# A change to a kernel

A Trainium2 kernel in raw Bass. Each change is traced through the code before it is run; then its result is given, and at the end why.

## The inputs

From the reference program:

~~~python
kernel_name = 'mk_dlrm_tower_d1_rec_r8_ea4f64'
~~~

The reference program's inputs, by name, type and shape:

~~~text
dense_ctx: float32 [1024, 16]
ids: int32 [1024, 32]
tbl_0: float32 [1000, 16]
tbl_1: float32 [12500, 16]
tbl_2: float32 [125000, 16]
tbl_3: float32 [12500, 16]
tbl_4: float32 [125000, 16]
tbl_5: float32 [1250, 16]
tbl_6: float32 [1000, 16]
tbl_7: float32 [1000, 16]
tbl_8: float32 [1250, 16]
tbl_9: float32 [125000, 16]
tbl_10: float32 [1000, 16]
tbl_11: float32 [12500, 16]
tbl_12: float32 [125000, 16]
tbl_13: float32 [125000, 16]
tbl_14: float32 [1000, 16]
tbl_15: float32 [1250, 16]
tbl_16: float32 [125000, 16]
tbl_17: float32 [12500, 16]
tbl_18: float32 [125000, 16]
tbl_19: float32 [12500, 16]
tbl_20: float32 [1000, 16]
tbl_21: float32 [12500, 16]
tbl_22: float32 [125000, 16]
tbl_23: float32 [125000, 16]
tbl_24: float32 [125000, 16]
tbl_25: float32 [1000, 16]
tbl_26: float32 [125000, 16]
tbl_27: float32 [1000, 16]
tbl_28: float32 [1250, 16]
tbl_29: float32 [1000, 16]
tbl_30: float32 [125000, 16]
tbl_31: float32 [12500, 16]
W_top1: float32 [208, 512]
b_top1: float32 [512]
W_top2: float32 [512, 256]
b_top2: float32 [256]
W_top3: float32 [256, 1]
L0_rec_W0: float32 [32, 32, 64]
L0_rec_W1: float32 [32, 64, 64]
L0_rec_W2: float32 [32, 64, 64]
~~~

## The kernel

This version passes the check below. Lines that stand in the diff are not repeated here, as marked.

~~~python
from contextlib import ExitStack
import concourse.bass as bass
from concourse import mybir
F32 = mybir.dt.float32
I32 = mybir.dt.int32
U32 = mybir.dt.uint32
ALU = mybir.AluOpType
RELU = mybir.ActivationFunctionType.Relu
SQUARE = mybir.ActivationFunctionType.Square
AX_X = mybir.AxisListType.X
B, M, D = 1024, 32, 16
K = 64
Q = 4
CHUNK = 512
PAIR = 2 * CHUNK
NP = B * D // PAIR
BP = PAIR // D
BC = CHUNK // D
GPP = BP // Q
T = M // Q
ST = 4
XT = 2
QB = 2
RING = 4
POOL_RING = 2
# ... lines 26 to 31 stand in the diff
for _p in range(2, NP):
    SLOTS += [(1, _p), (2, _p - 1)]
SLOTS += [(2, NP - 1)]
NS = len(SLOTS)
SLOT_OF = {s: i for i, s in enumerate(SLOTS)}
def v0_units(i):
    return 3 if i >= POOL_FROM else 4
# ... lines 39 to 56 stand in the diff
            return ctx.enter_context(nc.sbuf_tensor(name, shape, dt))
        def pb(name, shape):
            return ctx.enter_context(nc.psum_tensor(name, shape, F32))
        def sem(name):
            return ctx.enter_context(nc.semaphore(name))
        x0_dram = nc.dram_tensor("x0_scratch", [NP, 2 * M, PAIR], F32).ap()
        ids_sb = sb("ids_sb", [128, NP * GPP], I32)
        lim_sb = sb("lim_sb", [128, 2])
        rows_sb = sb("rows_sb", [128, NP * GPP], U32)
        gath = [sb(f"gath{i}", [128, GPP, D]) for i in range(2)]
# ... lines 67 to 82 stand in the diff
        wt3_sb = sb("wt3_sb", [128, F2 // 128])
        state = [sb(f"state{l}", [128, CHUNK]) for l in range(3)]
        z_sb = [sb(f"z{l}_sb", [128, NP, BC]) for l in range(3)]
# ... lines 86 to 91 stand in the diff
        wt2_sb = m_rep[:, spare + 2, :].rearrange("p (c f) -> p c f", f=F2)
        wt1a = m_rep[:, spare + 3, 0:F1]
        wt1b = m_rep[0:K + NCTX, spare + 3, F1:2 * F1]
        h1 = prod[:, 0:2, :, :].rearrange("p a b c -> p (a b) c")
        h2 = prod[:, 2, :, :]
        y_sb = prod[0:1, 3, 0, :]
        rep = [pb(f"rep{v}", [128, PAIR]) for v in range(2)]
        acc1 = pb("acc1", [128, CHUNK])
        acc2 = pb("acc2", [128, CHUNK])
        pair_sum = pb("pair_sum", [128, PAIR])
        acc0 = pair_sum[:, 0:CHUNK]
        acc_of = [acc0, acc1, acc2]
# ... lines 104 to 109 stand in the diff
        rows_ready = sem("rows_ready")
# ... lines 111 to 128 stand in the diff
        xb_ready = sem("xb_ready")
        unit_ready = sem("unit_ready")
        unit_used = sem("unit_used")
        pool_ready = sem("pool_ready")
        pool_used = sem("pool_used")
        state_ready = [sem(f"state_ready{l}") for l in range(3)]
        z_ready = [sem(f"z_ready{l}") for l in range(3)]
        z_in = [sem(f"z_in{i}") for i in range(2)]
        top_ready = sem("top_ready")
        top_read = sem("top_read")
        y_ready = sem("y_ready")
        out_done = sem("out_done")
        def after(eng, s, count):
            if count > 0:
                eng.wait_ge(s, count)
        def m_tiles(p, t, n):
            first = p % M_BUFS * T + t
            return m_rep[:, first:first + n, :]
# ... lines 147 to 156 stand in the diff
                eng.wait_ge(pool_ready, POOL_AT[("u", i)] + 1)
        block = ctx.enter_context(nc.Block())
        @block.sync
        def _(sp):
# ... lines 161 to 185 stand in the diff
                    for q in range(Q):
                        m = T * q + 2 * j
                        rows = x0_dram[p, m:m + 1, :]
                        src = bass.AP(rows.tensor, rows.offset, [[0, M], [1, 2 * PAIR]])
                        dst = m_tiles(p, 2 * j, 2)[M * q:M * q + M]
                        sp.dma_start(dst, src).then_inc(m_in[p % M_BUFS][j], 16)
            slot_read(sp, SLOT_OF[(2, NP - 3)])
            for src, dst in ((wt1[0:2 * K, :], wt1a), (wt1[2 * K:3 * K + NCTX, :], wt1b), (wt2, wt2_sb), (wt3, wt3_sb[:, :]),
                             (bt1, b1_sb[:, :]), (bt2, b2_sb[:, :]), (dense, z2c[K:K + NCTX, :])):
                sp.dma_start(dst, src).then_inc(top_in, 16)
            for half in range(2):
                ps = slice(NP // 2 * half, NP // 2 * half + NP // 2)
                for l, dst in ((0, z01[0:K, :]), (1, z01[K:2 * K, :]), (2, z2c[0:K, :])):
                    sp.wait_ge(z_ready[l], ps.stop)
                    v = dst.rearrange("k (p a b) -> k p a b", a=2, b=BC)
                    for a in range(2):
                        sp.dma_start(v[:, ps, a, :], z_sb[l][K * a:K * a + K, ps, :]).then_inc(z_in[half], 16)
            sp.wait_ge(y_ready, Q)
            sp.dma_start(out.rearrange("b one -> one b"), y_sb).then_inc(out_done, 16)
            sp.wait_ge(out_done, 16)
        @block.gpsimd
        def _(pool):
            def gather(first, count):
# ... lines 209 to 219 stand in the diff
                else:
                    pool.wait_ge(pool_used, at - POOL_RING + 1)
# ... lines 222 to 228 stand in the diff
                m_loaded(pool, p, T // 2 - 1)
                pool.wait_ge(xb_ready, i - POOL_FROM + 1)
                product(POOL_AT[("u", i)], m_tiles(p, T - 2, 2), xb[i % 2])
            pool.wait_ge(rows_ready, 1)
# ... lines 233 to 243 stand in the diff
            for i in range(POOL_FROM, NS):
                l, p = SLOTS[i]
                if l == 1:
                    unit(i)
                    gather(ahead, 4)
                    if p + 1 < NP:
                        layer0_product(p + 1)
                    gather(ahead + 4, 2)
                    ahead += 6
                else:
                    gather(ahead, 5)
                    unit(i)
                    gather(ahead + 5, 5)
                    ahead += 10
        @block.vector
        def _(dve):
            dve.wait_ge(ids_in, 32)
            nc.vector.tensor_scalar(rows_sb[:, :], ids_sb[:, :], lim_sb[:, 0:1], lim_sb[:, 1:2],
                                    ALU.min, ALU.add).then_inc(rows_ready, 1)
            dve.wait_ge(w0_in, 5 * 16)
# ... lines 264 to 276 stand in the diff
                                        ALU.mult).then_inc(unit_ready, 1)
            def sum_d(l, p):
# ... lines 279 to 295 stand in the diff
                    dve.wait_ge(rep0_ready, i + 1)
                for n, (v, u) in enumerate(order(i)):
                    if (v, u) == (1, 0):
# ... lines 299 to 306 stand in the diff
                        sum_d(1, p - 1)
                    if (v, u) == (1, 0) and l == 2 and 0 < p < NP - 2:
                        sum_d(0, p + 2)
                    if (v, u) == (1, 1) and l == 2 and p > 0:
                        sum_d(2, p - 1)
                    if (v, u) == (1, 1) and i == NS - 1:
                        sum_d(1, NP - 1)
            sum_d(2, NP - 1)
            dve.wait_ge(top_ready, 2 * (F1 + F2) // 128 + 1)
            for j in range(2, Q):
                nc.vector.tensor_copy(y_sb[:, B // Q * j:B // Q * j + B // Q],
                                      top[0][M * j:M * j + 1, 0:B // Q]).then_inc(y_ready, 1)
# ... lines 319 to 326 stand in the diff
                if l < 2 and p > 0:
                    act.wait_ge(rep1_ready, SLOT_OF[(l + 1, p - 1)] + 1)
                nc.scalar.activation(state[l][:, :], acc_of[l][:, :], RELU).then_inc(state_ready[l], 1)
            def relu_slot(i):
                act.wait_ge(unit_used, UNIT_BASE[i + 1])
                if i >= POOL_FROM:
                    act.wait_ge(pool_used, POOL_AT[("u", i)] + 1)
                relu_state(*SLOTS[i])
            def relu0(p):
# ... lines 336 to 348 stand in the diff
                for a in range(chunks):
                    for q in range(Q):
                        last = nc.scalar.copy(rep[v][M * q:M * q + M, CHUNK * a:CHUNK * a + CHUNK],
                                              state[l - 1][K * a + M * v:K * a + M * v + M, :])
                last.then_inc(rep1_ready if v else rep0_ready, 1)
            def copy_xb(i):
                if i < POOL_FROM:
                    return
                act.wait_ge(rep0_ready, i + 1)
# ... lines 358 to 383 stand in the diff
                    square(nxt, 0)
                if i > 3 and l == 2 and p + 2 < NP:
                    relu0(p + 2)
                at_once = 3 < i < NS - 1 and SLOTS[i + 1] == (2, SLOTS[i - 1][1])
# ... lines 388 to 395 stand in the diff
                if i > 1 and i != 3 and not at_once:
                    relu_slot(i - 1)
            relu_slot(NS - 1)
            act.wait_ge(top_in, 7 * 16)
            g = 0
            for half in range(2):
                for mt in range(F1 // 128):
                    act.wait_ge(top_ready, g + 1)
                    nc.scalar.activation(h1[:, mt, CHUNK * half:CHUNK * half + CHUNK], top[g % 4], RELU,
                                         bias=b1_sb[:, mt:mt + 1]).then_inc(top_read, 1)
                    g += 1
            for half in range(2):
                for mt in range(F2 // 128):
                    act.wait_ge(top_ready, g + 1)
                    nc.scalar.activation(h2[:, mt, CHUNK * half:CHUNK * half + CHUNK], top[g % 4], RELU,
                                         bias=b2_sb[:, mt:mt + 1]).then_inc(top_read, 1)
                    g += 1
            act.wait_ge(top_ready, g + 1)
            for j in range(2):
                nc.scalar.copy(y_sb[:, B // Q * j:B // Q * j + B // Q],
# ... lines 416 to 452 stand in the diff
                        last = nc.tensor.matmul(acc[K * a:K * a + K, :], w, src[:, k, CHUNK * a:CHUNK * a + CHUNK],
# ... lines 454 to 467 stand in the diff
                acc, w = acc_of[l], w_sb[l]
                pooled = i >= POOL_FROM
                after(pe, state_ready[l], p)
                for n, (v, u) in enumerate(order(i)):
                    pe.wait_ge(unit_ready, base + n + 1)
                    unit(acc, prod[:, (base + n) % RING], [w[:, v, 2 * u + k, :] for k in range(2)],
# ... lines 474 to 491 stand in the diff
                pe.wait_ge(z_in[half], 6 * 16)
                cols = slice(CHUNK * half, CHUNK * half + CHUNK)
                for mt in range(F1 // 128):
                    f = slice(128 * mt, 128 * mt + 128)
                    after(pe, top_read, g - 3)
                    nc.tensor.matmul(top[g % 4], wt1a[:, f], z01[:, cols], start=True, stop=False)
                    nc.tensor.matmul(top[g % 4], wt1b[:, f], z2c[:, cols], start=False, stop=True).then_inc(top_ready, 1)
                    g += 1
            for half in range(2):
                cols = slice(CHUNK * half, CHUNK * half + CHUNK)
                for mt in range(F2 // 128):
                    pe.wait_ge(top_read, max(g - 3, (half + 1) * (F1 // 128)))
                    for kt in range(F1 // 128):
                        last = nc.tensor.matmul(top[g % 4], wt2_sb[:, kt, 128 * mt:128 * mt + 128], h1[:, kt, cols],
                                                start=kt == 0, stop=kt == F1 // 128 - 1)
                    last.then_inc(top_ready, 1)
                    g += 1
            pe.wait_ge(top_read, g)
            for kt in range(F2 // 128):
                for j in range(Q):
                    last = nc.tensor.matmul(top[0][M * j:M * j + 1, 0:B // Q], wt3_sb[:, kt:kt + 1],
                                            h2[:, kt, B // Q * j:B // Q * j + B // Q],
                                            start=kt == 0, stop=kt == F2 // 128 - 1)
            last.then_inc(top_ready, 1)
def kernel(**inputs):
    import numpy as np
    import concourse.bacc as bacc
    from concourse.bass_utils import run_bass_kernel_spmd
    nc = bacc.Bacc("TRN2", target_bir_lowering=False, num_devices=1)
    tbls = [np.asarray(inputs[f"tbl_{f}"]) for f in range(M)]
    sizes = np.array([t.shape[0] for t in tbls])
    firsts = np.concatenate([[0], np.cumsum(sizes)[:-1]])
    w0 = np.asarray(inputs["L0_rec_W0"])
    k = np.arange(1, M // 2 + 1).reshape(ST, 1, Q) + np.zeros((1, M, 1), int)
    m = np.arange(M).reshape(1, M, 1) + np.zeros((ST, 1, Q), int)
    pm, ph = m.ravel(), (m + k).ravel() % M
    twice = (k.ravel() < M // 2).astype(np.float32)[:, None]
    def by_pair(a):
        return a.reshape(ST, 128, K).transpose(1, 0, 2)
# ... lines 531 to 537 stand in the diff
        return np.asarray(v).reshape(n, 128).T
    ids = np.asarray(inputs["ids"]).reshape(NP, Q, GPP, M).transpose(1, 3, 0, 2).reshape(128, -1)
    args = {
        "ids": ids,
        "limits": np.tile(np.stack([sizes - 1, firsts], 1).astype(np.float32), (Q, 1)),
# ... lines 543 to 551 stand in the diff
        "bt1": by_column(inputs["b_top1"], F1 // 128),
        "wt2": np.asarray(inputs["W_top2"]).reshape(F1 // 128, 128, F2).transpose(1, 0, 2),
        "bt2": by_column(inputs["b_top2"], F2 // 128),
        "wt3": by_column(inputs["W_top3"], F2 // 128),
        "dense": np.asarray(inputs["dense_ctx"]).T,
    }
    arrays, aps = {}, []
    for name, a in args.items():
        a = np.ascontiguousarray(a)
        arrays[f"in_{name}"] = a
        aps.append(nc.dram_tensor(f"in_{name}", a.shape, mybir.dt.from_np(a.dtype), kind="ExternalInput").ap())
    aps.append(nc.dram_tensor("out_y", (B, 1), F32, kind="ExternalOutput").ap())
    build(nc, *aps)
    r = run_bass_kernel_spmd(nc, [arrays], core_ids=[0])
    return r.results[0]["out_y"]
~~~

## The check

Each version is built for the chip and then run in the instruction-level simulator with its race detector on. The run must end, and the outputs must be finite and agree with the reference within bounds. A version can fail by a data race, a semaphore race, a deadlock, NaN or inf, wrong values, a read of memory that it has not written, or a refusal by the build. The simulator fills memory that was never written with NaN and refuses most reads of bytes that still belong to an earlier tile.

## Change 1, to the kernel above

~~~diff
--- before.py
+++ after.py
@@ -26,6 +26,9 @@
 M_BUFS = 3
 POOL_FROM = 3
 FIRST_RUN = 24
+WARM_FROM = 10
+WARM = 5
+EARLY = 2
 F1, F2 = 512, 256
 NCTX = 16
 SLOTS = [(1, 0), (2, 0), (1, 1)]
@@ -39,18 +42,20 @@
 UNIT_BASE = [0]
 for _i in range(NS):
     UNIT_BASE.append(UNIT_BASE[-1] + v0_units(_i) + 4)
+def sums_to(p):
+    return ST * (min(p, EARLY) - 1) + QB * max(p - EARLY, 0) if p > 0 else 0
 SUMS_AT = (0, 3)
 def order(i):
     if i == 0:
-        return [(0, 0), (0, 1), (1, 0), (1, 1), (0, 2), (1, 2), (0, 3), (1, 3)]
+        return [(v, u) for u in range(4) for v in range(2)]
     return [(0, u) for u in range(v0_units(i))] + [(1, u) for u in range(4)]
-POOL_SEQ = [("x", 2)]
+POOL_SEQ = [("x", p) for p in range(EARLY, 3)]
 for _i in range(POOL_FROM, NS):
     POOL_SEQ.append(("u", _i))
     if SLOTS[_i][0] == 1 and SLOTS[_i][1] + 1 < NP:
         POOL_SEQ.append(("x", SLOTS[_i][1] + 1))
 POOL_AT = {s: i for i, s in enumerate(POOL_SEQ)}
-def build(nc, ids, limits, tables, wa, wb, wd, sel, selt, w1, w2, wt1, bt1, wt2, bt2, wt3, dense, out):
+def build(nc, ids, limits, tables, wa, wb, wd, sel, early, copies, w1, w2, wt1, bt1, wt2, bt2, wt3, dense, out):
     ctx = ExitStack()
     with ctx:
         def sb(name, shape, dt=F32):
@@ -67,16 +72,15 @@
         x0c = [sb(f"x0c{i}", [2 * M, CHUNK]) for i in range(2)]
         x_rep = sb("x_rep", [128, PAIR])
         x_rot = sb("x_rot", [128, XT, PAIR])
-        xsq = sb("xsq", [2 * M, CHUNK])
+        xsq = sb("xsq", [128, CHUNK])
         sums_sq = sb("sums_sq", [128, QB, PAIR])
         m_rep = sb("m_rep", [128, M_BUFS * T, PAIR])
         wa_sb = sb("wa_sb", [128, ST, K])
         wb_sb = sb("wb_sb", [128, ST, K])
         w0_sb = sb("w0_sb", [128, ST, K])
-        wd_sb = sb("wd_sb", [2 * M, K])
-        wdiag_sb = sb("wdiag_sb", [2 * M, K])
-        sel_sb = sb("sel_sb", [2 * M, QB, 128])
-        selt_sb = sb("selt_sb", [128, QB, 2 * M])
+        wd_sb = sb("wd_sb", [128, K])
+        wdiag_sb = sb("wdiag_sb", [128, K])
+        sel_sb = sb("sel_sb", [128, QB, 128])
         w_sb = [None, sb("w1_sb", [128, 2, T, K]), sb("w2_sb", [128, 2, T, K])]
         b1_sb = sb("b1_sb", [128, F1 // 128])
         b2_sb = sb("b2_sb", [128, F2 // 128])
@@ -86,6 +90,12 @@
         xb = [sb(f"xb{i}", [128, PAIR]) for i in range(2)]
         prod = sb("prod", [128, RING, 2, PAIR])
         prod_pool = sb("prod_pool", [128, POOL_RING, 2, PAIR])
+        early_sb = xb[0][:, 0:(XT + ST) * 128]
+        sel0_sb = early_sb[:, 0:XT * 128].rearrange("p (t n) -> p t n", n=128)
+        selt_sb = early_sb[:, XT * 128:(XT + ST) * 128].rearrange("p (t n) -> p t n", n=128)
+        half_sb = xb[0][:, (XT + ST) * 128:(XT + ST) * 128 + XT * K].rearrange("p (t k) -> p t k", k=K)
+        wdiag0_sb = xb[0][:, PAIR - K:PAIR]
+        copies_sb = xb[1][:, 0:2 * 128].rearrange("p (v n) -> p v n", n=128)
         spare = (NP - 3) % M_BUFS * T
         z01 = m_rep[:, spare, :]
         z2c = m_rep[0:K + NCTX, spare + 1, :]
@@ -104,6 +114,7 @@
         top = [rep[0][:, 0:CHUNK], rep[0][:, CHUNK:PAIR], rep[1][:, 0:CHUNK], rep[1][:, CHUNK:PAIR]]
         ids_in = sem("ids_in")
         w0_in = sem("w0_in")
+        copies_in = sem("copies_in")
         w1_in = sem("w1_in")
         w2_in = sem("w2_in")
         top_in = sem("top_in")
@@ -111,18 +122,19 @@
         w0_summed = sem("w0_summed")
         w0_ready = sem("w0_ready")
         diag_summed = sem("diag_summed")
+        diag_taken = sem("diag_taken")
         diag_ready = sem("diag_ready")
         gathered = [sem(f"gathered{i}") for i in range(2)]
+        first_gathered = sem("first_gathered")
         x0_stored = sem("x0_stored")
         x0c_in = [sem(f"x0c_in{i}") for i in range(2)]
         x_in = sem("x_in")
         m_in = [[sem(f"m_in{i}_{j}") for j in range(T // 2)] for i in range(M_BUFS)]
         sums_ready = sem("sums_ready")
         sq_ready = sem("sq_ready")
-        sq_used = sem("sq_used")
+        first_sums = sem("first_sums")
+        first_sq = sem("first_sq")
         xsq_ready = sem("xsq_ready")
-        first_x = sem("first_x")
-        first_rep = sem("first_rep")
         l0_done = sem("l0_done")
         rep0_ready = sem("rep0_ready")
         rep1_ready = sem("rep1_ready")
@@ -147,10 +159,20 @@
         def m_loaded(eng, p, j):
             eng.wait_ge(m_in[p % M_BUFS][j], 16 * Q * (p // M_BUFS + 1))
         def x_multiplied(eng, p):
-            if p < 2:
-                eng.wait_ge(first_x, p + 1)
-            else:
-                eng.wait_ge(pool_ready, POOL_AT[("x", p)] + 1)
+            eng.wait_ge(pool_ready, POOL_AT[("x", p)] + 1)
+        def gathered_all(eng, p):
+            if p == 0:
+                eng.wait_ge(first_gathered, 16 * WARM_FROM)
+            eng.wait_ge(gathered[p % 2], 16 * (GPP * (p // 2 + 1) - (WARM_FROM if p % 2 == 0 else 0)))
+        def x0_stored_to(p):
+            return 16 * min(p, EARLY) + 32 * max(p - EARLY, 0)
+        def x0c_loaded(eng, p):
+            eng.wait_ge(x0c_in[p % 2], 32 * (p // 2) if p % 2 == 0 else 64 + 32 * (p // 2))
+        def first_squares(second, half):
+            tiles = sums_sq[:, :, :] if second else prod_pool[:, 0]
+            return tiles[:, :, CHUNK * half:CHUNK * half + CHUNK].rearrange("p t (b c) -> p b t c", b=2)
+        def by_block(sums):
+            return sums[:, :].rearrange("p (b t c) -> p b t c", b=2, t=2)
         def slot_read(eng, i):
             eng.wait_ge(unit_ready, UNIT_BASE[i + 1])
             if i >= POOL_FROM:
@@ -161,25 +183,33 @@
             sp.dma_start(ids_sb[:, :], ids).then_inc(ids_in, 16)
             sp.dma_start(lim_sb[:, :], limits).then_inc(ids_in, 16)
             for p in range(NP):
-                sp.wait_ge(gathered[p % 2], 16 * GPP * (p // 2 + 1))
-                for again in range(2):
+                gathered_all(sp, p)
+                rows = gath[p % 2][:, :, :].rearrange("r g d -> r (g d)")
+                if p == 1:
+                    for q in range(Q):
+                        at = M * (q // 2), PAIR // Q * (q % 2)
+                        sp.dma_start(x0c[1][at[0]:at[0] + M, at[1]:at[1] + PAIR // Q],
+                                     rows[M * q:M * q + M, :]).then_inc(x0c_in[1], 16)
+                for again in range(1 if p < EARLY else 2):
                     row = x0_dram[p, M * again:M * again + 1, :]
                     dst = bass.AP(row.tensor, row.offset, [[PAIR // Q, Q], [PAIR, M], [1, PAIR // Q]])
-                    sp.dma_start(dst, gath[p % 2][:, :, :].rearrange("r g d -> r (g d)")).then_inc(x0_stored, 16)
-                sp.wait_ge(x0_stored, 32 * (p + 1))
-                after(sp, l0_done, p - 1)
-                for a in range(2):
-                    sp.dma_start(x0c[p % 2][M * a:M * a + M, :],
-                                 x0_dram[p, 0:M, CHUNK * a:CHUNK * a + CHUNK]).then_inc(x0c_in[p % 2], 16)
-                if p > 0:
-                    x_multiplied(sp, p - 1)
-                rows = x0_dram[p, 0:1, :]
-                src = bass.AP(rows.tensor, rows.offset, [[PAIR, M], [0, Q], [1, PAIR]])
-                sp.dma_start(x_rep[:, :], src).then_inc(x_in, 16)
-                for t in range(XT):
-                    rows = x0_dram[p, 1 + Q * t:2 + Q * t, :]
-                    src = bass.AP(rows.tensor, rows.offset, [[PAIR, M], [PAIR, Q], [1, PAIR]])
-                    sp.dma_start(x_rot[:, t, :], src).then_inc(x_in, 16)
+                    sp.dma_start(dst, rows).then_inc(x0_stored, 16)
+                sp.wait_ge(x0_stored, x0_stored_to(p + 1))
+                if p > 1:
+                    after(sp, l0_done, p - 1)
+                    for a in range(2):
+                        sp.dma_start(x0c[p % 2][M * a:M * a + M, :],
+                                     x0_dram[p, 0:M, CHUNK * a:CHUNK * a + CHUNK]).then_inc(x0c_in[p % 2], 16)
+                if p >= EARLY:
+                    if p > EARLY:
+                        x_multiplied(sp, p - 1)
+                    row = x0_dram[p, 0:1, :]
+                    src = bass.AP(row.tensor, row.offset, [[PAIR, M], [0, Q], [1, PAIR]])
+                    sp.dma_start(x_rep[:, :], src).then_inc(x_in, 16)
+                    for t in range(XT):
+                        row = x0_dram[p, 1 + Q * t:2 + Q * t, :]
+                        src = bass.AP(row.tensor, row.offset, [[PAIR, M], [PAIR, Q], [1, PAIR]])
+                        sp.dma_start(x_rot[:, t, :], src).then_inc(x_in, 16)
                 if p >= M_BUFS:
                     slot_read(sp, SLOT_OF[(2, p - M_BUFS)])
                 for j in range(T // 2):
@@ -209,11 +239,13 @@
                 for n in range(first, min(first + count, NP * GPP)):
                     p, g = n // GPP, n % GPP
                     if g == 0:
-                        after(pool, x0_stored, 32 * (p - 1))
+                        after(pool, x0_stored, x0_stored_to(p - 1))
+                        if p == 3:
+                            pool.wait_ge(x0c_in[1], 16 * Q)
                     pool.indirect_dma_start(
                         out=gath[p % 2][:, g, :], out_offset=None, in_=tables,
                         in_offset=bass.IndirectOffsetOnAxis(ap=rows_sb[:, n:n + 1], axis=0),
-                    ).then_inc(gathered[p % 2], 16)
+                    ).then_inc(first_gathered if n < WARM_FROM else gathered[p % 2], 16)
             def product(at, in0, in1):
                 if at < POOL_RING:
                     pool.wait_ge(l0_done, at + 1)
@@ -222,7 +254,7 @@
                 nc.gpsimd.tensor_tensor(prod_pool[:, at % POOL_RING], in0, in1[:, None, :].to_broadcast([128, 2, PAIR]),
                                         ALU.mult).then_inc(pool_ready, 1)
             def layer0_product(p):
-                pool.wait_ge(x_in, 16 * (1 + XT) * (p + 1))
+                pool.wait_ge(x_in, 16 * (1 + XT) * (p - EARLY + 1))
                 product(POOL_AT[("x", p)], x_rot[:, :, :], x_rep)
             def unit(i):
                 l, p = SLOTS[i]
@@ -233,11 +265,11 @@
             gather(0, FIRST_RUN)
             pool.wait_ge(l0_done, 1)
             gather(FIRST_RUN, 2 * GPP - FIRST_RUN)
-            for n in range(8):
+            for n in range(7):
                 pool.wait_ge(unit_ready, 2 * n + 1)
                 gather(2 * GPP + 4 * n, 4)
             layer0_product(2)
-            for n in range(8, 10):
+            for n in range(7, 10):
                 pool.wait_ge(unit_ready, 2 * n + 1)
                 gather(2 * GPP + 4 * n, 4)
             ahead = 72
@@ -264,13 +296,12 @@
             nc.vector.tensor_tensor(w0_sb[:, 0:XT, :], wa_sb[:, 0:XT, :], wb_sb[:, 0:XT, :], ALU.add)
             nc.vector.tensor_tensor(wa_sb[:, XT:ST, :], wa_sb[:, XT:ST, :], wb_sb[:, XT:ST, :], ALU.add).then_inc(w0_summed, 1)
             dve.wait_ge(w0_summed, 1)
+            nc.vector.tensor_scalar(half_sb, w0_sb[:, 0:XT, :], 0.5, None, ALU.mult)
             nc.vector.tensor_scalar(w0_sb[:, XT:ST, :], wa_sb[:, XT:ST, :], 0.5, None, ALU.mult).then_inc(w0_ready, 1)
             dve.wait_ge(diag_summed, 1)
-            nc.vector.tensor_tensor(wdiag_sb[:, :], wd_sb[:, :], acc1[0:2 * M, 0:K], ALU.subtract).then_inc(diag_ready, 1)
-            def first_layer0(p):
-                dve.wait_ge(x_in, 16 * (1 + XT) * (p + 1))
-                nc.vector.tensor_tensor(prod_pool[:, p], x_rot[:, :, :], x_rep[:, None, :].to_broadcast([128, XT, PAIR]),
-                                        ALU.mult).then_inc(first_x, 1)
+            nc.vector.tensor_tensor(wdiag_sb[:, :], wd_sb[:, :], acc1[:, 0:K], ALU.subtract).then_inc(diag_taken, 1)
+            dve.wait_ge(diag_taken, 1)
+            nc.vector.tensor_tensor(wdiag0_sb, wdiag_sb[:, :], acc2[:, 0:K], ALU.subtract).then_inc(diag_ready, 1)
             def unit(number, in0, in1):
                 after(dve, unit_used, number - RING + 1)
                 nc.vector.tensor_tensor(prod[:, number % RING], in0, in1[:, None, :].to_broadcast([128, 2, PAIR]),
@@ -279,17 +310,8 @@
                 dve.wait_ge(state_ready[l], p + 1)
                 nc.vector.tensor_reduce(out=z_sb[l][:, p, :], in_=state[l][:, :].rearrange("k (b d) -> k b d", d=D),
                                         op=ALU.add, axis=AX_X).then_inc(z_ready[l], 1)
-            def second_chunk(l):
-                dve.wait_ge(state_ready[l], 1)
-                for q in range(Q):
-                    last = nc.vector.tensor_copy(rep[0][M * q:M * q + M, CHUNK:PAIR], state[l][K:K + M, :])
-                last.then_inc(first_rep, 1)
-                dve.wait_ge(first_rep, l + 1)
-            first_layer0(0)
             for i, (l, p) in enumerate(SLOTS):
                 base, nv = UNIT_BASE[i], v0_units(i)
-                if i < 2:
-                    second_chunk(i)
                 if i >= POOL_FROM:
                     dve.wait_ge(xb_ready, i - POOL_FROM + 1)
                 else:
@@ -299,8 +321,6 @@
                         dve.wait_ge(rep1_ready, i + 1)
                     m_loaded(dve, p, u)
                     unit(base + n, m_tiles(p, 2 * u, 2), rep[v])
-                    if (i, n) == (1, 1):
-                        first_layer0(1)
                     if (v, u) == (0, 1) and l == 1 and p < 3:
                         sum_d(0, p)
                     if (v, u) == ((1, 1) if p == 2 else (0, 1)) and l == 1 and p > 0:
@@ -319,8 +339,8 @@
         @block.scalar
         def _(act):
             for src, dst, signal in ((wa, wa_sb[:, :, :], w0_in), (wb, wb_sb[:, :, :], w0_in), (wd, wd_sb[:, :], w0_in),
-                                     (selt, selt_sb[:, :, :], w0_in), (sel, sel_sb[:, :, :], w0_in),
-                                     (w1, w_sb[1][:, :, :, :], w1_in), (w2, w_sb[2][:, :, :, :], w2_in)):
+                                     (early, early_sb, w0_in), (sel, sel_sb[:, :, :], w0_in),
+                                     (copies, copies_sb, copies_in), (w1, w_sb[1][:, :, :, :], w1_in), (w2, w_sb[2][:, :, :, :], w2_in)):
                 act.dma_start(dst, src).then_inc(signal, 16)
             def relu_state(l, p):
                 after(act, z_ready[l], p)
@@ -336,13 +356,14 @@
                 act.wait_ge(l0_done, p + 1)
                 relu_state(0, p)
             def square_x(p):
-                act.wait_ge(x0c_in[p % 2], 32 * (p // 2 + 1))
-                after(act, l0_done, p)
-                nc.scalar.activation(xsq[:, :], x0c[p % 2][:, :], SQUARE).then_inc(xsq_ready, 1)
-            def square(p, t):
-                act.wait_ge(sums_ready, QB * p + t + 1)
-                after(act, sq_used, p)
-                nc.scalar.activation(sums_sq[:, t, :], pair_sum[:, :], SQUARE).then_inc(sq_ready, 1)
+                x0c_loaded(act, p)
+                act.wait_ge(l0_done, p)
+                nc.scalar.activation(xsq[0:2 * M, :], x0c[p % 2][:, :], SQUARE).then_inc(xsq_ready, 1)
+            def square(p, n):
+                act.wait_ge(sums_ready, sums_to(p) + n + 1)
+                t = n if p < EARLY else XT + n
+                dst = prod_pool[:, p % 2, t, :] if t < XT else sums_sq[:, t - XT, :]
+                nc.scalar.activation(dst, pair_sum[:, :], SQUARE).then_inc(sq_ready, 1)
             def replicate(i, v, chunks=2):
                 l, p = SLOTS[i]
                 act.wait_ge(state_ready[l - 1], p + 1)
@@ -358,26 +379,31 @@
                 if i - 2 >= POOL_FROM:
                     act.wait_ge(pool_ready, POOL_AT[("u", i - 2)] + 1)
                 nc.scalar.copy(xb[i % 2][:, :], rep[0][:, :]).then_inc(xb_ready, 1)
-            square_x(0)
-            square(0, 0)
-            square(0, 1)
+            gathered_all(act, 0)
+            nc.scalar.activation(xsq[:, 0:PAIR // Q], gath[0][:, :, :].rearrange("r g d -> r (g d)"), SQUARE).then_inc(xsq_ready, 1)
+            act.wait_ge(first_sums, 1)
+            for half, sums in enumerate((pair_sum, rep[0])):
+                nc.scalar.activation(first_squares(0, half), by_block(sums), SQUARE).then_inc(first_sq, 1)
+            act.wait_ge(first_sums, 2)
+            nc.scalar.activation(first_squares(1, 0), by_block(rep[1]), SQUARE).then_inc(first_sq, 1)
+            for b, bank in enumerate((acc1, acc2)):
+                nc.scalar.activation(first_squares(1, 1)[:, b], bank[:, :].rearrange("p (t c) -> p t c", t=2),
+                                     SQUARE).then_inc(first_sq, 1)
             relu0(0)
-            replicate(0, 0, 1)
-            replicate(0, 1)
             relu_slot(0)
-            replicate(1, 0, 1)
             for i, (l, p) in enumerate(SLOTS):
                 if i == 0:
                     continue
                 nxt = p + 1 if l == 1 and p + 1 < NP else None
                 if i == 3:
                     relu_slot(2)
-                act.wait_ge(unit_ready, UNIT_BASE[i])
-                replicate(i, 1)
+                if i > 1:
+                    act.wait_ge(unit_ready, UNIT_BASE[i])
+                    replicate(i, 1)
                 if i < 3:
                     square_x(i)
-                    square(i, 0)
-                    square(i, 1)
+                    for n in range(ST if i < EARLY else QB):
+                        square(i, n)
                     relu0(i)
                 elif nxt is not None:
                     square_x(nxt)
@@ -388,8 +414,9 @@
                 if at_once:
                     relu_slot(i - 1)
                 if i + 1 < NS:
-                    act.wait_ge(unit_ready, UNIT_BASE[i] + v0_units(i))
-                    replicate(i + 1, 0)
+                    if i + 1 > 3:
+                        act.wait_ge(unit_ready, UNIT_BASE[i] + v0_units(i))
+                        replicate(i + 1, 0)
                     copy_xb(i + 1)
                 if i >= 3 and nxt is not None:
                     square(nxt, 1)
@@ -416,37 +443,80 @@
                                top[0][M * j:M * j + 1, 0:B // Q]).then_inc(y_ready, 1)
         @block.tensor
         def _(pe):
-            def pair_sums(p, t):
-                n = QB * p + t
-                pe.wait_ge(x0c_in[p % 2], 32 * (p // 2 + 1))
-                if t == 0:
-                    after(pe, state_ready[0], p)
+            def pair_sums(p, n):
+                x0c_loaded(pe, p)
+                if n == 0:
+                    pe.wait_ge(state_ready[0], p)
                 else:
-                    pe.wait_ge(sq_ready, n)
+                    pe.wait_ge(sq_ready, sums_to(p) + n)
+                t = n if p < EARLY else XT + n
+                w = sel0_sb[:, t, :] if t < XT else sel_sb[:, t - XT, :]
                 for a in range(2):
-                    last = nc.tensor.matmul(pair_sum[:, CHUNK * a:CHUNK * a + CHUNK], sel_sb[M * a:M * a + M, t, :],
+                    last = nc.tensor.matmul(pair_sum[:, CHUNK * a:CHUNK * a + CHUNK], w[M * a:M * a + M, :],
                                             x0c[p % 2][M * a:M * a + M, :], start=True, stop=True)
                 last.then_inc(sums_ready, 1)
-            def layer0(p):
-                pe.wait_ge(sq_ready, QB * p + QB)
+            def first_pair_sums():
+                gathered_all(pe, 0)
+                rows = gath[0][:, :, :].rearrange("r g d -> r (g d)")
+                c = PAIR // Q
+                pe.wait_ge(diag_ready, 1)
+                for sel_of, banks in ((sel0_sb, (pair_sum[:, 0:CHUNK], pair_sum[:, CHUNK:PAIR], rep[0][:, 0:CHUNK], rep[0][:, CHUNK:PAIR])),
+                                      (sel_sb, (rep[1][:, 0:CHUNK], rep[1][:, CHUNK:PAIR], acc1[:, :], acc2[:, :]))):
+                    for t in range(2):
+                        for q in range(Q):
+                            last = nc.tensor.matmul(banks[q][:, c * t:c * t + c], sel_of[M * q:M * q + M, t, :],
+                                                    rows[M * q:M * q + M, :], start=True, stop=True)
+                    last.then_inc(first_sums, 1)
+            def layer0_tile(w, src, start, stop):
+                for a in range(2):
+                    last = nc.tensor.matmul(acc0[K * a:K * a + K, :], w, src[:, CHUNK * a:CHUNK * a + CHUNK],
+                                            start=start, stop=stop)
+                return last
+            def first_diagonal(b):
+                c = PAIR // Q
+                for a in range(2):
+                    q = 2 * a + b
+                    nc.tensor.matmul(acc0[K * a:K * a + K, c * b:c * b + c], wdiag0_sb[M * q:M * q + M, :],
+                                     xsq[M * q:M * q + M, 0:c], start=False, stop=False)
+            def first_layer0():
+                pe.wait_ge(xsq_ready, 1)
+                pe.wait_ge(first_sq, 2)
+                for t in range(XT):
+                    layer0_tile(half_sb[:, t, :], prod_pool[:, 0, t, :], t == 0, False)
+                    first_diagonal(t)
+                pe.wait_ge(first_sq, 5)
                 for t in range(QB):
-                    for a in range(2):
-                        last = nc.tensor.matmul(acc0[K * a:K * a + K, :], w0_sb[:, XT + t, :],
-                                                sums_sq[:, t, CHUNK * a:CHUNK * a + CHUNK], start=t == 0, stop=False)
-                last.then_inc(sq_used, 1)
-                x_multiplied(pe, p)
-                at = p if p < 2 else POOL_AT[("x", p)] % POOL_RING
-                for t in range(XT):
-                    for a in range(2):
-                        last = nc.tensor.matmul(acc0[K * a:K * a + K, :], w0_sb[:, t, :],
-                                                prod_pool[:, at, t, CHUNK * a:CHUNK * a + CHUNK], start=False, stop=False)
-                if p >= 2:
+                    last = layer0_tile(w0_sb[:, XT + t, :], sums_sq[:, t, :], False, t == QB - 1)
+                last.then_inc(l0_done, 1)
+            def layer0_sums(p):
+                pe.wait_ge(sq_ready, sums_to(p + 1))
+                if p < EARLY:
+                    for t in range(XT):
+                        layer0_tile(half_sb[:, t, :], prod_pool[:, p % 2, t, :], t == 0, False)
+                for t in range(QB):
+                    layer0_tile(w0_sb[:, XT + t, :], sums_sq[:, t, :], p >= EARLY and t == 0, False)
+            def layer0_rest(p):
+                if p >= EARLY:
+                    x_multiplied(pe, p)
+                    at = POOL_AT[("x", p)] % POOL_RING
+                    for t in range(XT):
+                        last = layer0_tile(w0_sb[:, t, :], prod_pool[:, at, t, :], False, False)
                     last.then_inc(pool_used, 1)
                 pe.wait_ge(xsq_ready, p + 1)
+                w = wdiag0_sb if p < EARLY else wdiag_sb
                 for a in range(2):
-                    last = nc.tensor.matmul(acc0[K * a:K * a + K, :], wdiag_sb[M * a:M * a + M, :],
+                    last = nc.tensor.matmul(acc0[K * a:K * a + K, :], w[M * a:M * a + M, :],
                                             xsq[M * a:M * a + M, :], start=False, stop=True)
                 last.then_inc(l0_done, 1)
+            def copy_state(i, v):
+                l = SLOTS[i][0] - 1
+                pe.wait_ge(state_ready[l], SLOTS[i][1] + 1)
+                if i > 0:
+                    pe.wait_ge(unit_ready, UNIT_BASE[i] if i == 1 else UNIT_BASE[i - 1] + v0_units(i - 1))
+                for a in range(2):
+                    last = nc.tensor.matmul(rep[v][:, CHUNK * a:CHUNK * a + CHUNK], copies_sb[K * a:K * a + K, v, :],
+                                            state[l][K * a:K * a + K, :], start=True, stop=True)
+                last.then_inc(rep1_ready if v else rep0_ready, 1)
             def unit(acc, src, ws, start, stop, used):
                 for k, w in enumerate(ws):
                     for a in range(2):
@@ -454,14 +524,21 @@
                                                 start=start and k == 0, stop=stop and k == 1)
                 last.then_inc(used, 1)
             pe.wait_ge(w0_ready, 1)
-            for t in range(QB):
-                last = nc.tensor.matmul(acc1[0:2 * M, 0:K], selt_sb[:, t, :], w0_sb[:, XT + t, :], start=t == 0, stop=t == QB - 1)
+            for acc, w, first in ((acc1, w0_sb[:, XT:ST, :], XT), (acc2, half_sb, 0)):
+                for t in range(2):
+                    last = nc.tensor.matmul(acc[:, 0:K], selt_sb[:, first + t, :], w[:, t, :], start=t == 0, stop=t == 1)
             last.then_inc(diag_summed, 1)
-            pair_sums(0, 0)
-            pair_sums(0, 1)
+            pe.wait_ge(first_gathered, 16 * WARM_FROM)
             pe.wait_ge(diag_ready, 1)
-            layer0(0)
             pe.wait_ge(w1_in, 16)
+            for _ in range(WARM):
+                nc.tensor.matmul(acc2[0:K, :], w_sb[1][:, 0, 0, :], w_sb[1][:, 0, :, :].rearrange("p t k -> p (t k)"),
+                                 start=True, stop=True)
+            first_pair_sums()
+            first_layer0()
+            pe.wait_ge(copies_in, 16)
+            copy_state(0, 0)
+            copy_state(0, 1)
             pe.wait_ge(w2_in, 16)
             for i, (l, p) in enumerate(SLOTS):
                 base, nv = UNIT_BASE[i], v0_units(i)
@@ -474,18 +551,35 @@
                          n == 0, not pooled and n == nv + 3, unit_used)
                     if i >= 3 and l == 1 and p + 1 < NP and n in SUMS_AT:
                         pair_sums(p + 1, SUMS_AT.index(n))
-                    if i < 2 and n == 7:
-                        pair_sums(i + 1, 0)
-                    if i in (1, 2) and n == 1:
-                        pair_sums(i, 1)
-                    if i in (1, 2) and n == 3:
-                        layer0(i)
+                    if i == 0 and n == 7:
+                        copy_state(1, 0)
+                        pair_sums(1, 0)
+                        copy_state(1, 1)
+                        pair_sums(1, 1)
+                    if i == 1 and n < 2:
+                        pair_sums(1, 2 + n)
+                    if i == 1 and n == 2:
+                        layer0_sums(1)
+                        layer0_rest(1)
+                    if i == 1 and n == 3:
+                        copy_state(2, 0)
+                    if (i, n) == (1, 7):
+                        pair_sums(2, 0)
+                    if (i, n) == (2, 1):
+                        pair_sums(2, 1)
+                    if (i, n) == (2, 3):
+                        layer0_sums(2)
+                    if (i, n) == (2, 4):
+                        layer0_rest(2)
+                    if (i, n) == (2, 5):
+                        copy_state(3, 0)
                 if pooled:
                     at = POOL_AT[("u", i)]
                     pe.wait_ge(pool_ready, at + 1)
                     unit(acc, prod_pool[:, at % POOL_RING], [w[:, 0, T - 2 + k, :] for k in range(2)], False, True, pool_used)
                 if i >= 3 and l == 1 and p + 1 < NP:
-                    layer0(p + 1)
+                    layer0_sums(p + 1)
+                    layer0_rest(p + 1)
             pe.wait_ge(top_in, 7 * 16)
             g = 0
             for half in range(2):
@@ -531,7 +625,8 @@
     sel = np.zeros((M, ST * 128), np.float32)
     sel[pm, np.arange(ST * 128)] = 1
     sel[ph, np.arange(ST * 128)] = 1
-    sel = sel.reshape(M, ST, 128)[:, XT:]
+    sel = np.tile(sel.reshape(M, ST, 128), (Q, 1, 1))
+    copies = np.tile(np.eye(K, dtype=np.float32).reshape(K, 2, 1, M), (2, 1, Q, 1)).reshape(128, 2, 128)
     def by_tile(w):
         return np.asarray(w).reshape(Q, T, 2, M, K).transpose(0, 3, 2, 1, 4).reshape(128, 2, T, K)
     def by_column(v, n):
@@ -543,9 +638,10 @@
         "tables": np.concatenate(tbls, axis=0),
         "wa": by_pair(w0[pm, ph]),
         "wb": by_pair(np.where(twice, w0[ph, pm], np.zeros_like(w0[ph, pm]))),
-        "wd": np.tile(w0[np.arange(M), np.arange(M)], (2, 1)),
-        "sel": np.tile(sel, (2, 1, 1)),
-        "selt": np.tile(sel.transpose(2, 1, 0), (1, 1, 2)),
+        "wd": np.tile(w0[np.arange(M), np.arange(M)], (Q, 1)),
+        "sel": sel[:, XT:],
+        "early": np.concatenate([sel[:, :XT], sel.transpose(2, 1, 0)], axis=1).reshape(128, -1),
+        "copies": copies,
         "w1": by_tile(inputs["L0_rec_W1"]),
         "w2": by_tile(inputs["L0_rec_W2"]),
         "wt1": np.asarray(inputs["W_top1"]),
~~~

### Trace

1. Hunks in order.
- Constants WARM_FROM=10, WARM=5, EARLY=2; `sums_to`; an interleaved `order(0)`.
- Build arguments; xsq, wd, wdiag, sel grow to 128 partitions; `selt_sb` goes.
- Aliases in xb[0] (early, half, wdiag0) and xb[1] (copies).
- Semaphores copies_in, diag_taken, first_gathered, first_sums, first_sq; `sq_used`, `first_x`, `first_rep` go.
- Helpers with new counts for gathered, x0_stored, x0c_in.
- SP: x0c[1] straight from gath[1], no x_rep/x_rot for p<2.
- Pool: gather waits, earlier `layer0_product(2)`.
- DVE: half_sb, wdiag0; `first_layer0` and `second_chunk` removed.
- ACT: first squares from PSUM, fewer replicas.
- PE: warm matmuls, `first_pair_sums`, `first_layer0`, `copy_state`, a new schedule.
- Host: sel, early, copies, wd.

2. Alias extents. early_sb is columns 0:768 of xb[0], half_sb 768:896, wdiag0_sb 960:1024; disjoint. copies_sb is xb[1] 0:256. Could `copy_xb` overwrite them early? The first, i=3, writes xb[1] after rep0_ready>=4. Its fourth increment comes from `copy_state(3, 0)`, the last reader of copies_sb. i=4 writes xb[0], after ACT has passed l0_done>=2; layer 0 of p=1 is the last reader of early, half and wdiag0. Both close.

3. Setup. `w0_in` receives wa, wb, wd, early, sel: 80, matching `5 * 16`. half_sb reads w0_sb 0:XT after w0_summed. PE sums acc1 from selt tiles 2,3 and acc2 from tiles 0,1; lhsT [128,128] gives 128 rows. DVE reads acc1, raises diag_taken, waits, reads acc2, raises diag_ready. PE waits diag_ready before warming on acc2 and w1_in before reading w_sb[1]; 8*64=512 columns is one bank. Each DVE instruction takes only one PSUM tensor.

4. Gather counts. GPP=16. n=0..9 raise first_gathered to 160, n=10..15 raise gathered[0] to 96, the demand for p=0. For p=2 the demand is 16*22, matching 6+16. Can p=2 gathers fill the p=0 count for PE or ACT? Index 32 comes after `pool.wait_ge(l0_done, 1)`, which follows both those reads. The same wait protects gath[0] from overwriting, with x0_stored>=16 for the DRAM store. Index 48 waits for x0_stored>=32 and x0c_in[1]>=64, covering both readers of gath[1].

5. Stores and x0c. x0_stored_to gives 16, 32, 64, 96 for p+1=1..4, as issued. The m loads use rows up to 31, so one copy suffices for p<2; only x_rot reaches row 39, from p=2 on, where both copies exist. x0c[0] first loads at p=2 and is awaited at 32; x0c[1] gets 64 at p=1, 96 at p=3. p=3 waits l0_done>=2, so its increments cannot meet the p=1 wait. x_in is 48*(p-1), right for p=2.

6. first_pair_sums. Block q, rows 32q, goes to bank q, columns 256t. Do different row tiles meet in one bank? Each bank receives only its own q for both t, so no. The start flag at t=1 clears bits only, and nothing there accumulates. `by_block` reads (b t c), and the destination is column 256b of tile t in its half: matches q=2*half+b. For the second group, rep[1] is half 0, acc1/acc2 half 1. Start partition 96 is a legal row position by the Trainium skill's tensor engine page.

7. first_layer0. first_sq>=2 means pair_sum and rep[0] were read before acc0 is written; >=5 frees rep[1], acc1, acc2 before `copy_state` and units. start is set for t=0 only, once per 64-partition half, different quadrants, so neither clears the other by the PSUM page's quadrant rule. Diagonals add at columns 256b with row q=2a+b; the starting tile covered all 512 columns. xsq_ready>=1 covers xsq.

8. Algebra. p<2 uses half weights on four squared sums and wdiag0 = wd - both diagonal sums. p>=2 keeps products with full w0 for t<2 and wdiag_sb. copies: row k=32v+m maps to column 32q+m for every q, repeated for both a, equal to the old replication.

9. Removed `sq_used`. What stops sums_sq being overwritten? `square_x(p)` waits l0_done>=p before square(p, .), so layer 0 of p-1 has read it. prod_pool slot 1 is ACT-written for p=1; Pool's at=1 waits l0_done>=2. Slot 0 is read for p=0, and at=0 waits l0_done>=1. xsq is covered by the same wait.

10. Sum counts. sums_to(1)=0, (2)=4, (3)=6, (4)=8. p=1: four sums, sq_ready 1..4, `layer0_sums(1)` waits 4. p=2: pair_sums(2,1) waits 5, layer0_sums(2) waits 6. Middle p=8: sums_to=4+12=16, two more. Last p=15: 30, then 32. No mismatch.

11. copy_state hazards. Slot 1: unit_ready>=8 frees both rep tiles. Slot 2 v=0: >=12, four v0 units done, DVE on rep[1] only. Slot 3 v=0: >=20. Is state[0] overwritten while PE copies? relu0(1) waits l0_done 2, after the slot 0 copies; relu0(2) waits l0_done 3, after copy_state(2,0); PE completes in order. state[1] is rewritten by relu_slot(2) after unit_used 24. Two engines increment rep1_ready: ACT's third comes after unit_ready 16, which needed rep1_ready 2. rep0_ready's fifth follows copy_xb(3)'s wait for 4. Ordered.

12. Deadlock trial. PE after unit 7 needs state_ready[1]>=1, from relu_slot(0) on unit_used 8: available. pair_sums(1,1) needs square(1,0), which ACT runs next. PE (1,2) needs four squares, whose last two sums are issued at n=0,1. (1,3) needs relu0(1) and unit_ready 12; PE has used enough ring slots. Slot 2: ACT replicate(2,1) needs unit_ready 16, then squares 5,6, then relu0(2) needs l0_done 3 at (2,4), i.e. unit_ready 21, rep1_ready 3 already given. x_multiplied(2) needs pool_ready 1: Pool has gathered up to index 59, so p=2's rows are loaded, and x_in reaches 48 without slot 2. (2,5) needs state_ready[0]>=3, then copy_xb(3), then relu_slot(1), relu_slot(2). DVE's sum_d(0,1) and sum_d(1,0) in slot 2 find their states. No cycle.

13. Space: sizes per partition do not grow and selt_sb is removed.

14. Forecast: nothing found. The riskiest access is PE's copy into rep[0] during slots 1 and 2, closed by `UNIT_BASE[i - 1] + v0_units(i - 1)`; the aliases in xb close by rep0_ready 4 and l0_done 2. A pass is expected.

Verdict before the run: it passes the check (chance of passing: 85 in 100).

### Result

The version failed with a data race.

~~~text
PsumBankConflict: PSUM bank conflict (core 0): PE WRITE(pair_sum) and the earlier PE WRITE(pair_sum) both use PSUM bank 6, partitions 0-31, and nothing orders them: the earlier instruction is PE instruction #28 and engine PE is only synchronized with PE instructions through #17. PSUM collision: two Tensor Engine matmuls from different row tiles (stationary operands at SBUF partitions 0 and 32, tiling mode 32x64) write the same PSUM bank quadrant (partitions 0-63 and 0-63) without ordering. The PE array runs different row tiles of one tiling mode concurrently; on trn2 this is NRT error 1004 (PSUM_COLLISION) at 4 or more fp32 columns per matmul and silently wrong sums at 1-2 columns.
Prior Instruction I-3398 :  PE Matmult out=[dt.float32@pair_sum_set:[[1024, 64], [1, 256]]] in=[dt.float32@xsq_set:[[512, 32], [1, 256]], dt.float32@xb0_set+960:[[1024, 32], [1, 64]]] start_tensor_calc=False stop_tensor_calc=False tile_size=(32, 64) tile_position=(0, 0) 
Current Instruction I-3402 :  PE Matmult out=[dt.float32@pair_sum_set+256:[[1024, 64], [1, 256]]] in=[dt.float32@xsq_set+16384:[[512, 32], [1, 256]], dt.float32@xb0_set+33728:[[1024, 32], [1, 64]]] start_tensor_calc=False stop_tensor_calc=False tile_size=(32, 64) tile_position=(32, 0) 
~~~

## Trying a fix

Step 6 asked whether different row tiles meet in one bank, but only for `first_pair_sums`. Step 7 checked the diagonals for start flags, columns and the `xsq_ready` wait alone. In the message, two PE matmuls write bank 6, `pair_sum`, on partitions 0-63, from stationary partitions 0 and 32 in mode 32x64. They are `first_diagonal(0)` and `first_diagonal(1)` at a=0: q=2*a+b gives rows 0, then 32, while both outputs start at partition K*a=0. At a=1 the rows are 64, then 96, onto partitions 64-127. Disjoint columns do not help. PE has issued 4 setup, 5 warm, 16 sum and 2 layer matmuls before #28, the first diagonal; its wait for `first_sq` 2 vouches only through #17, the last matmul of the first sum group. The full-row matmuls between give no completion. A repair can make PE wait for both b=0 diagonals before b=1. One increment on the a=1 matmul does this. The other printed row-tiled writes change bank or quadrants with the row tile, or wait between.

~~~diff
--- before.py
+++ after.py
@@ -135,4 +135,5 @@
         first_sums = sem("first_sums")
         first_sq = sem("first_sq")
+        first_diag = sem("first_diag")
         xsq_ready = sem("xsq_ready")
         l0_done = sem("l0_done")
@@ -477,6 +478,7 @@
                 for a in range(2):
                     q = 2 * a + b
-                    nc.tensor.matmul(acc0[K * a:K * a + K, c * b:c * b + c], wdiag0_sb[M * q:M * q + M, :],
-                                     xsq[M * q:M * q + M, 0:c], start=False, stop=False)
+                    last = nc.tensor.matmul(acc0[K * a:K * a + K, c * b:c * b + c], wdiag0_sb[M * q:M * q + M, :],
+                                            xsq[M * q:M * q + M, 0:c], start=False, stop=False)
+                last.then_inc(first_diag, 1)
             def first_layer0():
                 pe.wait_ge(xsq_ready, 1)
@@ -484,4 +486,5 @@
                 for t in range(XT):
                     layer0_tile(half_sb[:, t, :], prod_pool[:, 0, t, :], t == 0, False)
+                    after(pe, first_diag, t)
                     first_diagonal(t)
                 pe.wait_ge(first_sq, 5)
~~~

Before `first_diagonal(1)` PE waits for `first_diag` 1, raised by the a=1 matmul of b=0. Matmuls complete in order, so that count covers both earlier row tiles. The increment stands before the wait in PE's own stream, so it cannot deadlock, and the second increment follows the wait. Start flags and sums stay as they were, at the price of one semaphore. The remaining risk is a later fault that this early stop hid in the new schedule. Chance of passing: 80 in 100.

The patched version passed the check.

The run confirms that one completion wait between the two diagonal calls removes the conflict and that the check finds no second fault behind it; the patched version was not run on a chip. The patch cures the fault. It gives up only the freedom of the b=1 diagonals to start before the b=0 ones complete. The second increment of `first_diag` is awaited by nothing.

## Why change 1 failed

The deciding rule is in the message and in the Trainium skill's PSUM page: different row tiles may not access one bank at the same time, and software must order them. Before the change, the diagonal's two row tiles wrote `acc0[K * a:K * a + K, :]`, one pair of quadrants each.

Whether a chip would be harmed was not tried. A true overlap at 256 columns would be error 1004; whether the 128-row matmuls between the diagonals already prevent an overlap is left open here.

The trace in hindsight. Step 7 went wrong. It walked through "Diagonals add at columns 256b with row q=2a+b" and asked only about `has_written` bits, column coverage and the `xsq_ready` wait. It never compared the row tiles of b=0 and b=1 writing one bank.

Step 6 had the right question, "Do different row tiles meet in one bank?", and closed it soundly for `first_pair_sums`, where each bank receives only its own q. The same question was not carried to the next function. In `layer0_rest` the two row tiles go to different quadrants, which still protects that form. Step 14 consequently named the wrong riskiest access. The semaphore counts recomputed from steps 4, 5 and 10 hold, and the patched version passed with them unchanged.

To carry over. When a change slices a matmul's contraction into row tiles of 32 or 64 rows, list for each block its weight start partition, output bank and output quadrants; two different row tiles of one tiling mode in one bank and quadrant need a completion wait or an explicit drain between them, even at disjoint columns and on the same engine.
